# A change to a kernel

A Trainium2 kernel in raw Bass. Each change is traced through the code before it is run; then its result is given, and at the end why.

## The inputs

From the reference program:

~~~python
kernel_name = 'mk_hybrid_d1_jaxref_r8_16f0fa'
~~~

The reference program's inputs, by name, type and shape:

~~~text
L0_attn_a_x: float32 [8, 512, 128]
L0_attn_a_in_proj_w: float32 [512, 128]
L0_attn_a_sel_proj_w: float32 [2072, 128]
L0_attn_a_out_proj_w: float32 [128, 512]
L0_attn_a_A_log: float32 [8]
L0_attn_a_dt_bias: float32 [8]
L0_attn_a_rms_weight: float32 [512]
L0_attn_b_in_proj_w: float32 [384, 128]
L0_attn_b_in_proj_b: float32 [384]
L0_attn_b_out_proj_w: float32 [128, 128]
L0_attn_b_out_proj_b: float32 [128]
L0_ffn_weight: float32 [128, 128]
L0_ffn_alpha: float32 [1]
L0_ffn_bias: float32 [128]
~~~

## The kernel

This version passes the check below. Parts that the changes do not touch are left out, as marked.

~~~python
from contextlib import ExitStack
import numpy as np
import concourse.bass as bass
from concourse import mybir
F32 = mybir.dt.float32
ALU = mybir.AluOpType
ACT = mybir.ActivationFunctionType
AX = mybir.AxisListType
BF16 = mybir.dt.bfloat16
F32R = mybir.dt.float32r
P = 128
NB = 8
NC = 4
NT = NB * NC
H = 8
HH = 4
N = 128
PD = 64
D = 128
UNITS = 2 * NB
AH = 16
# ... lines 22 to 28 stand in the diff
TERNARY = 0.7
TWO_PI = 2.0 * np.pi
# ... lines 31 to 57 left out
ENDING |= {f"{n}{t}" for t in range(4, 8) for n in ("T", "tout")}
ENDING |= {f"{n}{w}{g + at}" for g in range(2) for n in ("", "add") for w, at in (("O", 0), ("F", 2))}
# ... lines 60 to 65 stand in the diff
    for at, emit, ends in pieces:
        if k >= UNITS:
# ... lines 68 to 96 left out
def has_state(c, k):
    return not (isinstance(c, int) and c == NC - 1 and k >= 0)
# ... lines 99 to 119 stand in the diff
               ("sum", 1), ("rec", 1), ("wp", 1), ("w", 1), ("v", 5), ("v", 6), ("v", 7), ("a", 6), ("a", 7), ("h", 6), ("h", 7),
               ("xn", 0), ("xn", 1), ("ao", 2), ("st", 2), ("mv", 2), ("ao", 3), ("st", 3), ("mv", 3),
# ... lines 122 to 128 left out
def pi_parts():
    c1 = 6.28125
    c2 = float(np.float32(np.round((TWO_PI - c1) * 2.0 ** 21) / 2.0 ** 21))
    return c1, c2, float(np.float32(TWO_PI - c1 - c2))
def hybrid_block(nc, x, in_w, sel_w, out_w, a_log, dt_bias, rms_w, qkv_w, qkv_b, ob_w, ob_b, f_w, f_alpha, f_b, out):
    ctx = ExitStack()
    with ctx:
        def sb(name, shape):
            return ctx.enter_context(nc.sbuf_tensor(name, shape, F32))
        def sem(name):
            return ctx.enter_context(nc.semaphore(name))
        def after(eng, s, count):
            if not isinstance(count, int) or count > 0:
                eng.wait_ge(s, count)
# ... lines 143 to 145 left out
        xT_rows = nc.dram_tensor("xT_rows", [NT, D, P], F32, kind="Internal").ap()
# ... lines 147 to 156 left out
        even = sb("even", [P, 2])
        mhalf = sb("mhalf", [P, NB])
        zeros = sb("zeros", [P, P])
        w_sel_hi = ctx.enter_context(nc.sbuf_tensor("w_sel_hi", [P, 2 * H * N], F32R))
        w_sel_lo = ctx.enter_context(nc.sbuf_tensor("w_sel_lo", [P, 2 * H * N], F32R))
        w_in_hi = ctx.enter_context(nc.sbuf_tensor("w_in_hi", [P, H * PD], F32R))
        w_in_lo = ctx.enter_context(nc.sbuf_tensor("w_in_lo", [P, H * PD], F32R))
        w_scal = sb("w_scal", [P, P])
        w_out = sb("w_out", [P, 4, D])
        w_qkv = sb("w_qkv", [P, 3 * D])
        w_of = sb("w_of", [P, 2, D])
        bias3 = ctx.enter_context(nc.sbuf_tensor("bias3", [3, BIAS], BF16))
        ones3 = ctx.enter_context(nc.sbuf_tensor("ones3", [3, P], BF16))
        rms_c = sb("rms_c", [P, 4])
# ... lines 171 to 173 left out
        alpha_c = sb("alpha_c", [P, 1])
        turned = sb("turned", [P, NT * P])
        xnT = turned[:].rearrange("p (j t) -> p j t", t=P)
        scal = sb("scal", [P, NT, 24])
        packed = sb("packed", [P, NT, SC])
# ... lines 179 to 184 left out
        fsm = sb("fsm", [P, 4])
        area = sb("area", [P, 9216])
        x_all = area[:, 0:4096].rearrange("p (j d) -> p j d", d=D)
        sel_raw = area[:, 4096:6144].rearrange("p (r d) -> p r d", d=D)
        scal_raw = area[:, 6144:6272]
        in_raw = area[:, 6272:6784].rearrange("p (r d) -> p r d", d=D)
        out_raw = area[:, 6784:7296]
        qkv_raw = area[:, 7296:7680].rearrange("p (r d) -> p r d", d=D)
        ob_raw = area[:, 7680:7808]
        f_raw = area[:, 7808:7936]
        f_abs = area[:, 7936:8064]
        f_lo = area[:, 8064:8192]
        f_tern = area[:, 8192:8320]
        ks = area[:, 0:1024].rearrange("p (s e) -> p s e", s=NB)
        vals = area[:, 2048:3072].rearrange("p (e r) -> p e r", r=NB)
        vals_last = area[:, 2048:3072].rearrange("p (r e) -> p r e", r=NB)
        xres = area[:, 3072:4096].rearrange("p (s d) -> p s d", s=NB)
        xn = area[:, 4096:5120].rearrange("p (s d) -> p s d", s=NB)
# ... lines 203 to 219 left out
        xt = two("xt", P)
        xt_hi_both = ctx.enter_context(nc.sbuf_tensor("xt_hi", [P, 2, P], F32R))
        xt_lo_both = ctx.enter_context(nc.sbuf_tensor("xt_lo", [P, 2, P], F32R))
        xt_hi, xt_lo = [xt_hi_both[:, k] for k in range(2)], [xt_lo_both[:, k] for k in range(2)]
        sct = two("sct", SC)
# ... lines 225 to 227 left out
        bn, cn = two("bn", HH * N), two("cn", HH * N)
# ... lines 229 to 233 left out
        yT_both = sb("yT", [P, 8 * P])
        yT = [yT_both[:, 0:4 * P], yT_both[:, 4 * P:8 * P]]
        ysq = sb("ysq", [P, 4 * P])
# ... lines 237 to 244 stand in the diff
        wide = [turned[:, 1024 * k:1024 * k + 1024] for k in range(4)] + [prod[:, 0], prod[:, 1]] + arow
        ps = ctx.enter_context(nc.psum_tensor("ps", [P, 8, 512], F32))
        BK_B, BK_C, BK_T, BK_G, BK_Y, BK_F0, BK_M, BK_F1 = range(8)
        BK_F = (BK_F0, BK_F1)
        ld_x = [sem(f"ld_x{c}") for c in range(NC)]
        ld_scal, ld_sel, ld_w, ld_small = sem("ld_scal"), sem("ld_sel"), sem("ld_w"), sem("ld_small")
        ld_bias, bias_in, bias_split = sem("ld_bias"), sem("bias_in"), sem("bias_split")
# ... lines 252 to 258 stand in the diff
        b_pe, c_pe, u_pe, tb_pe, tc_pe, g_pe = (sem(n) for n in ("b_pe", "c_pe", "u_pe", "tb_pe", "tc_pe", "g_pe"))
        y_pe, s_pe, o_pe = sem("y_pe"), sem("s_pe"), sem("o_pe")
        l_dve, m_dve, yi_dve, y_dve = (sem(n) for n in ("l_dve", "m_dve", "yi_dve", "y_dve"))
        s_dve, q_dve, o_dve = (sem(n) for n in ("s_dve", "q_dve", "o_dve"))
        bs_act, c_act, bT_act, cT_act, u_act, ysq_act = (sem(n) for n in ("bs_act", "c_act", "bT_act", "cT_act", "u_act", "ysq_act"))
        band_pool, bn_pool, cn_pool, wu_pool = sem("band_pool"), sem("bn_pool"), sem("cn_pool"), sem("wu_pool")
        f_red, f_prod = sem("f_red"), sem("f_prod")
        fx_in, rows_free, f_pe, f_q, f_T, f_x, f_exp, f_v, f_g, f_n = ([sem(f"{n}{g}") for g in range(2)] for n in (
            "fx_in", "rows_free", "f_pe", "f_q", "f_T", "f_x", "f_exp", "f_v", "f_g", "f_n"))
        tv, ta, tp, tg, out_done = (sem(n) for n in ("end_vector", "end_scalar", "end_tensor", "end_gpsimd", "out_done"))
        block = ctx.enter_context(nc.Block())
        def bank(k):
            return ps[:, k, :]
# ... lines 272 to 275 left out
        bank_of = [7, 6, 7, 6, 7, 5, 7, 5]
        (Z, AZ, EZ, LZ, RZ, DT, ES, LAM, OM, GAM, DEL, V, NLA, ALPHA, BETA, VP, PHI, R1, R2, DEC, SUF, G1, DIF, TMP) = (
            small[:, k, :] for k in range(24))
# ... lines 279 to 281 left out
        def _(sp):
            sp.dma_start(scal_raw, sel_w[2 * H * N + 3 * H - P:2 * H * N + 3 * H, :]).then_inc(ld_scal, 16)
            for c in range(NC):
                sp.dma_start(x_all[:, NB * c:NB * (c + 1), :], x_rows[c]).then_inc(ld_x[c], 16)
            def spread(v, n):
                return v.unsqueeze(0).broadcast_to([P, n])
            smalls = [(dtb[:], spread(dt_bias, H)), (alog[:], spread(a_log, H)),
                      (alpha_c[:], spread(f_alpha, 1))]
            for dst, src in smalls:
# ... lines 291 to 313 stand in the diff
                sp.dma_start(decay_rows[P * k:P * (k + 1), :], rows_sb[:, 1, k, :]).then_inc(rows_stored, 16)
# ... lines 315 to 336 stand in the diff
            with sp.Fori(1, NC - 1) as c:
                for b in range(NB):
# ... lines 339 to 341 left out
            for p in range(4):
                sp.wait_ge(tv, TV["af", p])
                sp.dma_start(out_rows[NC - 1][:, pair(p)], xres[:, pair(p)]).then_inc(out_done, 16)
            sp.wait_ge(out_done, 64)
# ... lines 346 to 352 left out
            return bank([(BK_B, BK_C), (BK_G, BK_Y)][g][use[1] % 2 if use[0] == "KV" else 0])
        def q_bank(g):
# ... lines 355 to 360 stand in the diff
            return row.unsqueeze(2).broadcast_to([P, NB * AH, AD])
        w_bank = [bank(BK_M), bank(BK_T)]
# ... lines 363 to 366 left out
        def _(pool):
# ... lines 368 to 399 left out
            pool.tensor_tensor(bias_row, bias_mid, bias_parts[1], ALU.subtract).then_inc(bias_split, 1)
            pool.wait_ge(bias_split, 4)
            pool.tensor_copy(bias_parts[2], bias_row).then_inc(bias_split, 1)
            pool.wait_ge(pp, PP["T", NC - 1, 1])
            pool.wait_ge(bias_split, 5)
            for g in range(2):
                pool.memset(state[:, 4 * g:4 * g + 4], 0.0).then_inc(rows_free[g], 16)
# ... lines 407 to 410 left out
            def add_b(c, k):
# ... lines 412 to 414 left out
                if has_state(c, k - 2):
                    after(pool, s_pe, n - 1)
# ... lines 417 to 426 stand in the diff
                h, n = k % 2, UNITS * c + k
                pool.wait_ge(c_act, n + 1)
                after(pool, tc_pe, n - 1)
                rotate(cn[h], cc_[h], cs[h]).then_inc(cn_pool, 1)
            def weigh_u(c, k):
# ... lines 432 to 438 stand in the diff
            def rms_root(c, g):
                rr = rr_f[:, half(g)]
                pool.wait_ge(o_dve, NB * c + 4 * g + 4)
                pool.tensor_tensor(rr, oraw[:, half(g), D], eps_rms[:, half(g)], ALU.add).then_inc(f_g[g], 1)
                pool.wait_ge(f_g[g], g_step("ms", c))
                pool.tensor_tensor(rr, rr, mhalf[:, half(g)], ALU.pow).then_inc(f_g[g], 1)
            def ln_root(c, k, g):
                rs = rs_f[:, half(g)]
                pool.wait_ge(f_v[g], v_step(f"var{k}", c))
                pool.tensor_tensor(rs, mv_f[:, half(g), 1], eps_ln[:, half(g)], ALU.add).then_inc(f_g[g], 1)
                pool.tensor_scalar(sh_f[:, half(g)], mv_f[:, half(g), 0], -1.0, 0.0, ALU.mult, ALU.add).then_inc(f_g[g], 1)
# ... lines 450 to 489 left out
            def tick(ins, name):
                nonlocal done
                done += 1
                ins.then_inc(tg, 1)
                assert TG[name] == done, (name, done)
# ... lines 495 to 520 left out
        def _(act):
            def evac(dst, src):
                return act.activation(dst, src, ACT.Copy)
            count = done = 0
            def tick(ins, name=None):
                nonlocal count
                count += 1
# ... lines 528 to 533 stand in the diff
                if c < NC:
# ... lines 535 to 540 left out
                if c >= 1:
                    for g in range(2):
# ... lines 543 to 584 stand in the diff
                after(act, y_pe, 2 * (tile - 2) + 2)
                if has_state(c, k - 4):
                    after(act, wu_pool, 2 * (tile - 2) + 2)
                evac(u_nat[i2], bank(BK_M)).then_inc(u_act, 1)
            def b_turn(c, k, part):
# ... lines 590 to 613 stand in the diff
                h, n = k % 2, UNITS * c + k
                act.wait_ge(tb_pe, n + 1)
                after(act, g_pe, n - 1)
                evac(bT[h], bank(BK_T)).then_inc(bT_act, 1)
            def cT_out(c, k):
# ... lines 619 to 621 left out
                evac(cT[h], bank(BK_T)).then_inc(cT_act, 1)
# ... lines 623 to 628 left out
            def f_T_out(c, t):
                act.wait_ge(f_pe[t % 2], use_done(("T", t), c))
# ... lines 631 to 636 left out
            def f_kv_out(c, q):
                after(act, f_red, 2 * NB * c)
                act.wait_ge(f_pe[q // 2], use_done(("KV", q), c))
                rows = f_bank(("KV", q), c).rearrange("p (s e) -> p s e", s=2)
# ... lines 641 to 656 left out
            def f_softmax_exp(c, g):
                act.wait_ge(f_v[g], v_step("sub", c))
                rows = att[:, 4 * P * g:4 * P * (g + 1)]
# ... lines 660 to 678 left out
            def step(c, k, pieces, first=False, last=False):
# ... lines 680 to 703 left out
                else:
# ... lines 705 to 719 left out
                    at_span(pieces, c, k, 0.765, 0.882, first)
# ... lines 721 to 727 stand in the diff
            c_turn(0, 0, 1)
            u_out(0, 0)
            act.wait_ge(pp, PP["W", 6])
            tick(evac(w_qkv[:], bank(bank_of[6])[:, 0:3 * D]), ("W", 6))
            act.wait_ge(pp, PP["W", 7])
            tick(evac(w_of[:].rearrange("p k d -> p (k d)"), bank(bank_of[7])[:, 0:2 * D]), ("W", 7))
            run_chunks(act, step, pieces)
            for q in range(2, 4):
                rows = f_bank(("KV", q), NC - 1).rearrange("p (s e) -> p s e", s=2)
# ... lines 737 to 754 left out
            for g in range(2):
                act.wait_ge(rows_free[g], 16 * NC)
        @block.vector
        def _(dve):
            count = 0
            def tick(ins, name=None, wait=False):
                nonlocal count
                count += 1
                ins.then_inc(pv, 1)
                if name is not None:
                    assert PV[name] == count, (name, count)
                if wait:
                    dve.wait_ge(pv, count)
# ... lines 768 to 774 stand in the diff
                        last = dve.bn_stats(stats4[:, c, b], x_all[:, NB * c + b, :])
                    tick(last, ("bn", c), wait=True)
# ... lines 777 to 794 stand in the diff
            tick(dve.tensor_tensor(tiles(Z), scal[:, :, 0:8], per_head, ALU.add), None, True)
            tick(dve.scalar_tensor_tensor(AZ, Z, -1.0, Z, ALU.mult, ALU.max), "az")
# ... lines 797 to 802 stand in the diff
            tick(dve.tensor_scalar(OM, LAM, -1.0, 1.0, ALU.mult, ALU.add))
            dve.wait_ge(pa, PA["lz"])
            dve.wait_ge(pv, count)
            tick(dve.tensor_tensor(DT, RZ, LZ, ALU.add), "dt", True)
            dve.wait_ge(pa, PA["a"])
            per_head = a_pos[:].unsqueeze(1).broadcast_to([P, NT, H])
            tick(dve.scalar_tensor_tensor(tiles(NLA), tiles(DT), -1.0, per_head, ALU.mult, ALU.mult), "nla")
            tick(dve.tensor_tensor(tiles(V), tiles(DT), scal[:, :, 16:24], ALU.mult), "v", True)
# ... lines 811 to 821 stand in the diff
            tick(dve.tensor_tensor(BETA, DEL, ALPHA, ALU.mult), "beta")
            dve.wait_ge(pp, PP["phi"])
# ... lines 824 to 830 stand in the diff
            tick(dve.tensor_scalar(R1, PHI, pi32, -pi32, ALU.min, ALU.max), None, True)
            tick(dve.scalar_tensor_tensor(R2, R1, -1.0, R1, ALU.mult, ALU.max), None, True)
            tick(dve.tensor_scalar(R2, R2, -1.0, float(np.pi / 2), ALU.mult, ALU.add), "red")
            dve.wait_ge(pp, PP["shifts"])
            tick(dve.tensor_tensor(G1, GAM, bank(5)[:, 0:NT * H], ALU.add))
            tick(dve.tensor_copy(TMP, bank(5)[:, NT * H:2 * NT * H]), None, True)
            dve.wait_ge(pa, PA["suf"])
            tick(dve.tensor_tensor(packed[:, :, SW:SW + H], tiles(G1), tiles(SUF), ALU.mult))
            tick(dve.tensor_tensor(DIF, GAM, TMP, ALU.subtract), None, True)
            pairs = packed[:, :, BAND:BAND + 2 * H].rearrange("p j (h k) -> p j h k", k=2)
# ... lines 841 to 858 stand in the diff
                dve.wait_ge(band_pool, n + 1)
                after(dve, m_dve, n - 1)
                dve.tensor_tensor_scan(lmat[h], arow[i2][:, HH * P * h:HH * P * (h + 1)], band[h], 0.0,
                                       ALU.mult, ALU.add).then_inc(l_dve, 1)
# ... lines 863 to 868 left out
            def y_of(c, k, inter):
                h, i2, n = k % 2, (k // 2) % 2, UNITS * c + k
# ... lines 871 to 874 left out
                if inter:
                    dve.wait_ge(drow_in[i2], 32 * (NB // 2 * c + k // 4 + 1))
# ... lines 877 to 879 left out
                    dve.tensor_tensor(dst, bank(BK_Y)[:, 0:2 * P], yinter[:], ALU.add).then_inc(y_dve, 1)
                else:
                    dve.tensor_copy(dst, bank(BK_Y)[:, 0:2 * P]).then_inc(y_dve, 1)
            def state_of(c, k):
                h, i2, n = k % 2, (k // 2) % 2, UNITS * c + k
                b = (k // 2) % NB
                st = state[:, b, HH * PD * h:HH * PD * (h + 1)].rearrange("p (h q) -> p h q", q=PD)
                dve.wait_ge(s_pe, n + 1)
# ... lines 888 to 894 stand in the diff
                tile = NB * c + b
                dve.wait_ge(ysq_act, tile + 1)
                after(dve, o_pe, tile)
                dve.tensor_reduce(ysum[:], ysq[:].rearrange("p (t j) -> p t j", j=4), AX.X, ALU.add).then_inc(q_dve, 1)
# ... lines 899 to 917 left out
            def f_add(c, what):
                g = what[1] % 2
                dve.wait_ge(f_pe[g], use_done(what, c))
                rows = xres[:, half(g), :].rearrange("p j d -> p (j d)")
# ... lines 922 to 979 left out
            def step(c, k, pieces, first=False, last=False):
# ... lines 981 to 998 left out
                else:
# ... lines 1000 to 1012 left out
                    at_span(pieces, c, k, 0.52, 0.92, first)
# ... lines 1014 to 1029 stand in the diff
                nonlocal done
                done += 1
# ... lines 1032 to 1042 left out
            def shift_of(g):
                rows = att_s[:, half(g)]
# ... lines 1045 to 1048 left out
            def weights_into(dst, g, at, n):
                rows = q_bank(g)[:, AH * NB * at:AH * NB * (at + n)].rearrange("p (s h r) -> p s h r", s=n, r=NB)
                return dve.tensor_tensor(dst.rearrange("p s (r h) -> p s h r", r=NB), rows,
                                         asum[:, 4 * g + at:4 * g + at + n].unsqueeze(3).broadcast_to([P, n, AH, NB]), ALU.mult)
            def weights(g):
# ... lines 1054 to 1058 left out
                own = w_bank[g].rearrange("p (s x) -> p s x", s=4)
# ... lines 1060 to 1065 left out
            def values_of(s):
                dve.wait_ge(tv, TV["w", s // 4])
                row = w_bank[s // 4][:, AH * NB * (s % 4):AH * NB * (s % 4 + 1)]
# ... lines 1069 to 1073 left out
            def add_to_x(p, src, of, name):
                dve.wait_ge(tp, TP[of, p])
                rows = xres[:, pair(p), :].rearrange("p j d -> p (j d)")
# ... lines 1077 to 1138 left out
        def _(pe):
            count = 0
            def tick(ins, name):
                nonlocal count
                count += 1
                ins.then_inc(pp, 1)
                assert PP[name] == count, (name, count)
            def turn(k, src, into=0):
                for q, s in enumerate(src):
                    last = pe.transpose(bank(k)[:, into + P * q:into + P * q + P], s, ident[:])
                return last
# ... lines 1150 to 1154 left out
            tick(turn(0, [scal_raw]), "scal_w")
            pe.wait_ge(pv, PV["bn", 0])
# ... lines 1157 to 1162 stand in the diff
                        pe.wait_ge(pv if g else pa, (PV if g else PA)["xn", c, g])
                        after(pe, pa, PA["T", c - 1, g] if c else 0)
                        tick(turn(1 + g, [xn_pro[c % 2][:, 4 * g + q, :] for q in range(4)]), ("T", c, g))
                if c >= 1:
                    for g in range(2):
                        pe.wait_ge(pa, PA["T", c - 1, g])
                        after(pe, pv, PV["scal", c - 2, g] if c >= 2 else 0)
                        for q in range(4):
# ... lines 1171 to 1191 stand in the diff
            pe.matmul(bank(0)[:, col], upto[:], V, start=True, stop=False)
            tick(pe.matmul(bank(0)[:, col], ones[:], VP, start=False, stop=True), "phi")
            pe.matmul(bank(1)[:, col], upto[:], NLA, start=True, stop=True)
            pe.matmul(bank(2)[:, col], later[:], NLA, start=True, stop=True)
# ... lines 1196 to 1202 stand in the diff
            pe.wait_ge(pv, PV["beta"])
# ... lines 1204 to 1212 stand in the diff
                pe.matmul(out, xt_lo[i2], hi, start=False, stop=True).then_inc(signal, 1)
            def project_u(c, k):
                tile = NB * c + k // 2
                pe.wait_ge(xl_dve, tile + 1)
# ... lines 1217 to 1219 left out
            def project_b(c, k):
                h, i2, n = k % 2, (k // 2) % 2, UNITS * c + k
                pe.wait_ge(xl_dve, NB * c + k // 2 + 1)
                after(pe, bs_act, n)
                at = HH * N * h
                three_passes(i2, bank(BK_B), w_sel_hi[:, at:at + HH * N], w_sel_lo[:, at:at + HH * N], b_pe)
            def project_c(c, k):
                h, i2, n = k % 2, (k // 2) % 2, UNITS * c + k
                pe.wait_ge(xl_dve, NB * c + k // 2 + 1)
                after(pe, c_act, n)
                at = HH * N * (2 + h)
# ... lines 1231 to 1252 left out
            def outputs(c, k, inter):
                h, i2, n = k % 2, (k // 2) % 2, UNITS * c + k
# ... lines 1255 to 1349 left out
            def step(c, k, pieces, first=False, last=False):
# ... lines 1351 to 1376 left out
                else:
# ... lines 1378 to 1396 left out
                    if ok(k):
                        scores(c, k)
# ... lines 1399 to 1408 stand in the diff
            done = 0
            def end_tick(ins, name):
# ... lines 1411 to 1414 left out
            def add_rows(p, s, n):
# ... lines 1416 to 1419 left out
                at = P * (s % 2)
# ... lines 1421 to 1486 left out
~~~

## The check

Each version is built for the chip and then run in the instruction-level simulator with its race detector on. The run must end, and the outputs must be finite and agree with the reference within bounds. A version can fail by a data race, a semaphore race, a deadlock, NaN or inf, wrong values, a read of memory that it has not written, or a refusal by the build. The simulator fills memory that was never written with NaN and refuses most reads of bytes that still belong to an earlier tile.

## Change 1, to the kernel above

~~~diff
--- before.py
+++ after.py
@@ -22,7 +22,6 @@
 AD = D // AH
 BIAS_Q, BIAS_KV, BIAS_F, BIAS_O = 0, 4 * D, 8 * D, 12 * D
 BIAS = 16 * D
-BIAS_IN = 5 * D
 SC = 48
 COS, SIN, BAND, SW, CD = 0, 8, 16, 32, 40
 EPS_LN, EPS_RMS = 1e-5, 1e-6
@@ -60,6 +59,8 @@
 def place(pieces, name, emit):
     pieces.append((PLACE[name], emit, name in ENDING))
     pieces.sort(key=lambda piece: piece[0] % UNITS)
+def first_chunk(c):
+    return isinstance(c, int) and c == 0
 def in_ending(c):
     return isinstance(c, int) and c == NC - 1
 def at_span(pieces, c, k, low, high, first):
@@ -99,21 +100,21 @@
 def numbered(steps):
     return {name: at + 1 for at, name in enumerate(steps) if name is not None}
 PA = numbered(["scal_w"] + [n for c in range(NC + 1) for n in
-                            ([("xn", c, 0)] if c < NC else []) + ([("T", c - 1, 0), ("T", c - 1, 1)] if c else [])] +
-              ["abs", "a", ("W", 0), ("W", 1), "ez", "es", "lz", "alpha", "dec", "suf", "cd", ("W", 2), "rows_a", "rows",
-               "sin", "packed"] + [("W", g) for g in (3, 4, 6, 7)])
-PA["xnT"] = PA["T", NC - 1, 1]
-PV = numbered(["even"] + [n for c in range(NC + 1) for n in
-                          ([("bn", c), ("aggr", c)] if c < NC else []) + ([("xn", c - 1, 1)] if c else [])] +
-              [("scal", c, g) for c in range(NC) for g in range(2)] +
-              [None, "az"] + [None] * 5 + ["dt", "nla", "v", None, None, "vp", ("lo", 0), None, None, "beta"] +
-              [None] * 7 + ["red", None, None, None, None, None, "packed", ("lo", 1), ("lo", 2), None, None,
-                            ("lo", 3), ("lo", 4), None, None, "tern", "w_out"])
+                            ([("xn", c, 0)] if c < NC else []) + ([("T", c - 1, 0), ("T", c - 1, 1)] if c else []) +
+                            ([("W", c - 3)] if c >= 3 else [])] +
+              ["abs", "a", ("W", 2), ("W", 3), "ez", "es", "lz", ("W", 4), "alpha", "dec", "suf", "cd", "rows_a", "rows",
+               "sin", "packed", ("W", 6), ("W", 7)])
+PV = numbered(["even"] + [n for c in range(NC + 2) for n in
+                          ([("bn", c), ("aggr", c)] if c < NC else []) + ([("xn", c - 1, 1)] if 1 <= c <= NC else []) +
+                          ([("lo", c - 4)] if c >= 4 else []) + ([("scal", c - 2, 0), ("scal", c - 2, 1)] if c >= 2 else [])] +
+              [None, "az", None, None, ("lo", 2), None, None, None, "dt", "nla", "v", None, None, "vp", ("lo", 3), None, None, "beta"] +
+              [None, None, "phi_read"] + [None] * 4 + ["red", None, None, None, None, None, "packed", None, None,
+                            ("lo", 4), None, None, "tern", "w_out"])
 PV["scal"] = PV["scal", NC - 1, 1]
 PP = numbered(["scal_w"] + [n for c in range(NC + 1) for n in
                             ([("T", c, 0), ("T", c, 1)] if c < NC else []) +
-                            ([("scal", c - 1, 0), ("scal", c - 1, 1)] if c else [])] +
-              [("W", 0), ("W", 1), "phi", "cums", ("W", 2), "rows", "shifts"] + [("W", g) for g in range(3, 8)])
+                            ([("scal", c - 1, 0), ("scal", c - 1, 1)] if c else []) + ([("W", c - 2)] if 2 <= c <= 3 else [])] +
+              [("W", 2), ("W", 3), ("W", 4), "phi", "cums", "rows", "shifts"] + [("W", g) for g in range(5, 8)])
 TV = numbered([("q", 0), ("q", 1), ("s", 0), ("q", 2), ("s", 1), ("s", 2), ("s", 3), ("max", 0), ("sub", 0), ("q", 4), ("s", 4),
                ("sum", 0), ("rec", 0), ("wp", 0), ("w", 0), ("v", 0), ("v", 1), ("q", 5), ("s", 5), ("q", 6), ("s", 6), ("s", 7),
                ("max", 1), ("sub", 1), ("ao", 0), ("st", 0), ("mv", 0), ("ao", 1), ("st", 1), ("mv", 1),
@@ -237,8 +238,8 @@
         ysum = sb("ysum", [P, P])
         state = sb("state", [P, NB, H * PD])
         xn_pro = [state[:, 2 * k:2 * k + 2].rearrange("p a (b d) -> p (a b) d", d=D) for k in range(2)]
-        bias_row, bias_mid = state[0:1, 4:6].rearrange("o a b -> o (a b)")[:, 0:BIAS_IN], state[0:1, 6:8].rearrange("o a b -> o (a b)")[:, 0:BIAS_IN]
-        bias_parts = [yT_both[0:1, 320 * k:320 * k + BIAS_IN // 2].bitcast(BF16) for k in range(3)]
+        bias_row, bias_mid = state[0:5, 4, 0:D], state[0:5, 5, 0:D]
+        bias_parts = [yT_both[0:5, D * k:D * k + D // 2].bitcast(BF16) for k in range(3)]
         oraw = sb("oraw", [P, NB, 132])
         q_last = sb("q_last", [P, 2, D])
         w_last = sb("w_last", [P, 3, AH * NB])
@@ -252,7 +253,7 @@
         consts = sem("consts")
         pv, pg, pa, pp = sem("pro_vector"), sem("pro_gpsimd"), sem("pro_scalar"), sem("pro_tensor")
         rows_stored = sem("rows_stored")
-        xT_stored, xh_act, xl_dve = sem("xT_stored"), sem("xh_act"), sem("xl_dve")
+        xT_first, xT_stored, xh_act, xl_dve = sem("xT_first"), sem("xT_stored"), sem("xh_act"), sem("xl_dve")
         packed_done = sem("packed_done")
         xt_in, sct_in = [sem("xt_in0"), sem("xt_in1")], [sem("sct_in0"), sem("sct_in1")]
         arow_in, drow_in = [sem("arow_in0"), sem("arow_in1")], [sem("drow_in0"), sem("drow_in1")]
@@ -291,23 +292,31 @@
                 sp.dma_start(dst, src).then_inc(ld_small, 16)
             with nc.allow_non_contiguous_dma("four columns of weights"):
                 sp.dma_start(rms_c[:], rms_w.rearrange("(j p) -> p j", p=P)).then_inc(ld_small, 16)
-            sp.dma_start(bias_row[:, 0:3 * D], qkv_b.unsqueeze(0)).then_inc(ld_bias, 16)
-            sp.dma_start(bias_row[:, 3 * D:4 * D], f_b.unsqueeze(0)).then_inc(ld_bias, 16)
-            sp.dma_start(bias_row[:, 4 * D:5 * D], ob_b.unsqueeze(0)).then_inc(ld_bias, 16)
+            sp.dma_start(bias_row[0:3], qkv_b.rearrange("(r d) -> r d", d=D)).then_inc(ld_bias, 16)
+            sp.dma_start(bias_row[3:4], f_b.unsqueeze(0)).then_inc(ld_bias, 16)
+            sp.dma_start(bias_row[4:5], ob_b.unsqueeze(0)).then_inc(ld_bias, 16)
             for j in range(2):
                 sp.dma_start(sel_raw[N // 2 * j:N // 2 * (j + 1)],
                              sel_w[0:2 * H * N, :].rearrange("(r p j) d -> j p r d", j=2, p=N // 2)[j]).then_inc(ld_sel, 16)
             for dst, src in [(in_raw, in_w.rearrange("(r p) d -> p r d", p=P)), (out_raw, out_w),
                              (qkv_raw, qkv_w.rearrange("(r p) d -> p r d", p=P)), (ob_raw, ob_w), (f_raw, f_w)]:
                 sp.dma_start(dst, src).then_inc(ld_w, 16)
-            for c in range(NC):
+            def store_turned(c):
                 sp.wait_ge(pa, PA["T", c, 1])
-                sp.dma_start(xT_rows[NB * c:NB * (c + 1)].rearrange("j d t -> d j t"), xnT[:, NB * c:NB * (c + 1), :]).then_inc(xT_stored, 16)
+                sp.dma_start(xT_rows[NB * c:NB * (c + 1)].rearrange("j d t -> d j t"),
+                             xnT[:, NB * c:NB * (c + 1), :]).then_inc(xT_stored if c else xT_first, 16)
+            store_turned(0)
+            store_turned(1)
+            sp.wait_ge(xT_first, 16)
+            for b in range(2):
+                sp.dma_start(xt[b], xT_rows[b]).then_inc(xt_in[b], 16)
+            store_turned(2)
+            store_turned(3)
             sp.wait_ge(bias_split, 5)
             for k, part in enumerate(bias_parts):
-                for at, src, n in ((BIAS_Q, 0, 1), (BIAS_KV, D, 2), (BIAS_F, 3 * D, 1), (BIAS_O, 4 * D, 1)):
-                    sp.dma_start(bias3[k:k + 1, at:at + 4 * D].rearrange("o (r d) -> o r d", d=n * D),
-                                 part[:, src:src + n * D].unsqueeze(1).broadcast_to([1, 4 // n, n * D])).then_inc(bias_in, 16)
+                for at, n, j, row in ((BIAS_Q, 1, 0, 0), (BIAS_KV, 2, 0, 1), (BIAS_KV, 2, 1, 2), (BIAS_F, 1, 0, 3), (BIAS_O, 1, 0, 4)):
+                    sp.dma_start(bias3[k:k + 1, at:at + 4 * D].rearrange("o (r n d) -> o r n d", n=n, d=D)[:, :, j],
+                                 part[row:row + 1].unsqueeze(1).broadcast_to([1, 4 // n, D])).then_inc(bias_in, 16)
             sp.wait_ge(pa, PA["rows"])
             for k in range(2):
                 sp.dma_start(alpha_rows[P * k:P * (k + 1), :], rows_sb[:, 0, k, :]).then_inc(rows_stored, 16)
@@ -315,22 +324,22 @@
             def tile_loads(c, b):
                 i2 = b % 2
                 tile = NB * c + b
-                after(sp, xl_dve, tile - 1)
-                sp.dma_start(xt[i2], xT_rows[tile]).then_inc(xt_in[i2], 16)
+                if not (first_chunk(c) and b < 2):
+                    after(sp, xl_dve, tile - 1)
+                    sp.dma_start(xt[i2], xT_rows[tile]).then_inc(xt_in[i2], 16)
                 after(sp, l_dve, 2 * (tile - 2) + 2)
                 sp.dma_start(arow[i2], alpha_of_tile[tile].unsqueeze(0)
                              .broadcast_to([P, H * P])).then_inc(arow_in[i2], 16)
                 after(sp, y_dve, 2 * (tile - 2) + 2)
                 if has_state(c, 2 * (b - 2)):
                     after(sp, s_dve, 2 * (tile - 2) + 2)
-                sp.dma_start(sct[i2], packed[:, tile, :]).then_inc(sct_in[i2], 16)
+                if not first_chunk(c):
+                    sp.dma_start(sct[i2], packed[:, tile, :]).then_inc(sct_in[i2], 16)
                 rows = decay_of_tile[tile]
                 for k in range(2):
                     sp.dma_start(drow[i2][64 * k:64 * k + 64].rearrange("p (r t) -> p r t", t=P),
                                  rows[k].unsqueeze(0).broadcast_to([64, 4, P])).then_inc(drow_in[i2], 16)
-            sp.wait_ge(pv, PV["packed"])
-            sp.wait_ge(pa, PA["packed"])
-            sp.wait_ge(xT_stored, 16 * NC)
+            sp.wait_ge(xT_stored, 16 * (NC - 1))
             sp.wait_ge(rows_stored, 64)
             for b in range(NB):
                 tile_loads(0, b)
@@ -355,6 +364,14 @@
             return bank(BK_F[g])
         def by_row(a):
             return a.rearrange("p (r e) -> p r e", r=NB)
+        def scalars(c, k):
+            return packed[:, k // 2] if first_chunk(c) else sct[(k // 2) % 2]
+        def scalars_ready(eng, c, k):
+            if not first_chunk(c):
+                eng.wait_ge(sct_in[(k // 2) % 2], 16 * (NB // 2 * (c - 1) + k // 4 + 1))
+            elif k == 0:
+                eng.wait_ge(pv, PV["packed"])
+                eng.wait_ge(pa, PA["packed"])
         def query_of(row):
             return row.unsqueeze(1).broadcast_to([P, NB, D])
         def weights_of(row):
@@ -417,10 +434,10 @@
                 rotate(bn[h], bc[h], bs[h]).then_inc(bn_pool, 1)
             def band_of(c, k):
                 h, i2, n = k % 2, (k // 2) % 2, UNITS * c + k
-                pool.wait_ge(sct_in[i2], 16 * (NB // 2 * c + k // 4 + 1))
+                scalars_ready(pool, c, k)
                 after(pool, l_dve, n - 1)
                 mask = bandm[:].rearrange("p (a k) -> p a k", k=2).unsqueeze(1).broadcast_to([P, HH, P // 2, 2])
-                vals = sct[i2][:, BAND + 2 * HH * h:BAND + 2 * HH * (h + 1)].rearrange("p (h k) -> p h k", k=2)
+                vals = scalars(c, k)[:, BAND + 2 * HH * h:BAND + 2 * HH * (h + 1)].rearrange("p (h k) -> p h k", k=2)
                 pool.tensor_tensor(band[h].rearrange("p (h a k) -> p h a k", h=HH, k=2), mask,
                                   vals.unsqueeze(2).broadcast_to([P, HH, P // 2, 2]), ALU.mult).then_inc(band_pool, 1)
             def add_c(c, k):
@@ -432,7 +449,9 @@
                 h, i2, n = k % 2, (k // 2) % 2, UNITS * c + k
                 pool.wait_ge(u_act, NB * c + k // 2 + 1)
                 after(pool, s_pe, n - 1)
-                w = sct[i2][:, SW + HH * h:SW + HH * h + HH].unsqueeze(2).broadcast_to([P, HH, PD])
+                if first_chunk(c):
+                    scalars_ready(pool, c, k)
+                w = scalars(c, k)[:, SW + HH * h:SW + HH * h + HH].unsqueeze(2).broadcast_to([P, HH, PD])
                 pool.tensor_tensor(wu[h].rearrange("p (h q) -> p h q", q=PD),
                                    u_nat[i2][:, HH * PD * h:HH * PD * (h + 1)].rearrange("p (h q) -> p h q", q=PD),
                                    w, ALU.mult).then_inc(wu_pool, 1)
@@ -528,6 +547,13 @@
                 ins.then_inc(pa, 1)
                 if name is not None:
                     assert PA[name] == count, (name, count)
+            def high_part(g):
+                act.wait_ge(pp, PP["W", g])
+                tick(evac(w_sel_hi[:, 512 * g:512 * g + 512] if g < 4 else w_in_hi[:], bank(bank_of[g])), ("W", g))
+            def x_high(c, b):
+                act.wait_ge(xt_in[b % 2], 16 * (NB // 2 * c + b // 2 + 1))
+                after(act, c_pe, 2 * (NB * c + b) - 2)
+                evac(xt_hi[b % 2], xt[b % 2]).then_inc(xh_act, 1)
             act.wait_ge(pp, PP["scal_w"])
             tick(evac(w_scal[:], bank(0)[:, 0:P]), "scal_w")
             for c in range(NC + 1):
@@ -543,42 +569,34 @@
                         act.wait_ge(pp, PP["T", c - 1, g])
                         at = NB * (c - 1) + 4 * g
                         tick(evac(xnT[:, at:at + 4, :].rearrange("p j t -> p (j t)"), bank(1 + g)), ("T", c - 1, g))
-            assert PA["xnT"] == count
+                if c >= 3:
+                    high_part(c - 3)
             act.wait_ge(ld_w, 80)
             tick(act.activation(f_abs, f_raw, ACT.Abs, accum_out=fsm[:, 0:1]), "abs")
             act.wait_ge(ld_small, 64)
             tick(act.activation(a_pos[:], alog[:], ACT.Exp), "a")
-            for g in range(2):
-                act.wait_ge(pp, PP["W", g])
-                tick(evac(w_sel_hi[:, 512 * g:512 * g + 512], bank(bank_of[g])), ("W", g))
+            high_part(2)
+            high_part(3)
             act.wait_ge(pv, PV["az"])
             tick(act.activation(EZ, AZ, ACT.Exp, scale=-1.0), "ez")
             act.wait_ge(pv, PV["scal"])
             tick(act.activation(tiles(ES), scal[:, :, 8:16], ACT.Exp, scale=-1.0), "es")
             act.wait_ge(pa, PA["ez"])
             tick(act.activation(LZ, EZ, ACT.Ln, bias=1.0), "lz")
+            high_part(4)
+            x_high(0, 0)
             act.wait_ge(pv, PV["nla"])
             tick(act.activation(ALPHA, NLA, ACT.Exp), "alpha")
             act.wait_ge(pp, PP["cums"])
             tick(act.activation(DEC, bank(1)[:, 0:NT * H], ACT.Exp), "dec")
             tick(act.activation(SUF, bank(2)[:, 0:NT * H], ACT.Exp), "suf")
             tick(act.activation(packed[:, :, CD:CD + H], tiles(bank(3)[:, 0:NT * H]), ACT.Exp), "cd")
-            act.wait_ge(pp, PP["W", 2])
-            tick(evac(w_sel_hi[:, 1024:1536], bank(bank_of[2])), ("W", 2))
             act.wait_ge(pp, PP["rows"])
             tick(evac(rows_sb[:, 0, :, 1:P], bank(4)[:, 0:2 * P].rearrange("p (k t) -> p k t", k=2)[:, :, 1:P]), "rows_a")
             tick(evac(rows_sb[:, 1, :, :], bank(4)[:, 2 * P:4 * P].rearrange("p (k t) -> p k t", k=2)), "rows")
             act.wait_ge(pv, PV["red"])
             tick(act.activation(packed[:, :, SIN:SIN + H], tiles(R1), ACT.Sin), "sin")
             tick(act.activation(packed[:, :, COS:COS + H], tiles(R2), ACT.Sin), "packed")
-            act.wait_ge(pp, PP["W", 3])
-            tick(evac(w_sel_hi[:, 1536:2048], bank(bank_of[3])), ("W", 3))
-            act.wait_ge(pp, PP["W", 4])
-            tick(evac(w_in_hi[:], bank(bank_of[4])), ("W", 4))
-            def x_high(c, b):
-                act.wait_ge(xt_in[b % 2], 16 * (NB // 2 * c + b // 2 + 1))
-                after(act, c_pe, 2 * (NB * c + b) - 2)
-                evac(xt_hi[b % 2], xt[b % 2]).then_inc(xh_act, 1)
             def u_out(c, k):
                 i2, tile = (k // 2) % 2, NB * c + k // 2
                 act.wait_ge(u_pe, tile + 1)
@@ -590,24 +608,24 @@
                 h, i2, n = k % 2, (k // 2) % 2, UNITS * c + k
                 if part == 0:
                     act.wait_ge(b_pe, n + 1)
-                    act.wait_ge(sct_in[i2], 16 * (NB // 2 * c + k // 4 + 1))
+                    scalars_ready(act, c, k)
                     after(act, bn_pool, n - 1)
                 for q in (2 * part, 2 * part + 1):
                     for dst, at in ((bc, COS), (bs, SIN)):
                         last = act.activation(dst[h][:, N * q:N * q + N], bank(BK_B)[:, N * q:N * q + N], ACT.Copy,
-                                              scale=sct[i2][:, at + HH * h + q:at + HH * h + q + 1])
+                                              scale=scalars(c, k)[:, at + HH * h + q:at + HH * h + q + 1])
                 if part == 1:
                     last.then_inc(bs_act, 1)
             def c_turn(c, k, part):
                 h, i2, n = k % 2, (k // 2) % 2, UNITS * c + k
                 if part == 0:
                     act.wait_ge(c_pe, n + 1)
-                    act.wait_ge(sct_in[i2], 16 * (NB // 2 * c + k // 4 + 1))
+                    scalars_ready(act, c, k)
                     after(act, cn_pool, n - 1)
                 for q in (2 * part, 2 * part + 1):
                     for dst, at in ((cc_, COS), (cs, SIN)):
                         last = act.activation(dst[h][:, N * q:N * q + N], bank(BK_C)[:, N * q:N * q + N], ACT.Copy,
-                                              scale=sct[i2][:, at + HH * h + q:at + HH * h + q + 1])
+                                              scale=scalars(c, k)[:, at + HH * h + q:at + HH * h + q + 1])
                 if part == 1:
                     last.then_inc(c_act, 1)
             def bT_out(c, k):
@@ -721,7 +739,8 @@
                     if ok(k + 1, 1):
                         c_turn(c, k + 1, 1)
                     at_span(pieces, c, k, 0.882, 1, first)
-            x_high(0, 0)
+            act.wait_ge(xT_first, 16)
+            act.wait_ge(xT_stored, 16 * (NC - 1))
             b_turn(0, 0, 0)
             b_turn(0, 0, 1)
             c_turn(0, 0, 0)
@@ -768,7 +787,11 @@
             dve.memset(rows_sb[:, 0, :, 0:1], 0.0)
             dve.wait_ge(consts, 3)
             tick(dve.tensor_reduce(even[:], ident[:].rearrange("p (a k) -> p k a", k=2), AX.X, ALU.add), "even")
-            for c in range(NC + 1):
+            def low_part(g):
+                dve.wait_ge(pa, PA["W", g])
+                hi, lo = (w_sel_hi[:, 512 * g:512 * g + 512], w_sel_lo[:, 512 * g:512 * g + 512]) if g < 4 else (w_in_hi[:], w_in_lo[:])
+                tick(dve.tensor_tensor(lo, bank(bank_of[g]), hi.bitcast(F32), ALU.subtract), ("lo", g))
+            for c in range(NC + 2):
                 if c < NC:
                     dve.wait_ge(ld_x[c], 16)
                     for b in range(NB):
@@ -777,18 +800,21 @@
                     for b in range(NB):
                         last = dve.bn_aggr(mv4[:, c, b], stats4[:, c, b])
                     tick(last, ("aggr", c))
-                if c >= 1:
+                if 1 <= c <= NC:
                     dve.wait_ge(pg, 4 * c)
                     after(dve, pp, PP["T", c - 3, 1] if c >= 3 else 0)
                     for b in range(NB // 2, NB):
                         last = dve.tensor_scalar(xn_pro[(c - 1) % 2][:, b], x_all[:, NB * (c - 1) + b, :],
                                                  mv4[:, c - 1, b, 0:1], rstd4[:, c - 1, b:b + 1], ALU.subtract, ALU.mult)
                     tick(last, ("xn", c - 1, 1))
-            for c in range(NC):
-                for g in range(2):
-                    dve.wait_ge(pp, PP["scal", c, g])
-                    tick(dve.tensor_copy(scal[:, NB * c + 4 * g:NB * c + 4 * g + 4, :],
-                                         bank(3 + g).rearrange("p (j e) -> p j e", e=P)[:, :, P - 24:P]), ("scal", c, g))
+                if c >= 4:
+                    low_part(c - 4)
+                if c >= 2:
+                    for g in range(2):
+                        dve.wait_ge(pp, PP["scal", c - 2, g])
+                        at = NB * (c - 2) + 4 * g
+                        tick(dve.tensor_copy(scal[:, at:at + 4, :],
+                                             bank(3 + g).rearrange("p (j e) -> p j e", e=P)[:, :, P - 24:P]), ("scal", c - 2, g))
             dve.wait_ge(ld_small, 64)
             dve.wait_ge(pv, PV["scal"])
             per_head = dtb[:].unsqueeze(1).broadcast_to([P, NT, H])
@@ -797,6 +823,7 @@
             tick(dve.tensor_scalar(RZ, Z, 0.0, None, ALU.max))
             W = NB * H
             tick(dve.memset(VP[:, 0:W], 0.0))
+            low_part(2)
             dve.wait_ge(pa, PA["es"])
             tick(dve.tensor_scalar(TMP, ES, 1.0, None, ALU.add), None, True)
             tick(dve.reciprocal(LAM, TMP), None, True)
@@ -811,11 +838,7 @@
             for c in range(1, NC):
                 tick(dve.tensor_tensor(VP[:, W * c:W * (c + 1)], VP[:, W * (c - 1):W * c], V[:, W * (c - 1):W * c], ALU.add),
                      "vp" if c == NC - 1 else None, True)
-            def low_part(g):
-                dve.wait_ge(pa, PA["W", g])
-                hi, lo = (w_sel_hi[:, 512 * g:512 * g + 512], w_sel_lo[:, 512 * g:512 * g + 512]) if g < 4 else (w_in_hi[:], w_in_lo[:])
-                tick(dve.tensor_tensor(lo, bank(bank_of[g]), hi.bitcast(F32), ALU.subtract), ("lo", g))
-            low_part(0)
+            low_part(3)
             tick(dve.tensor_tensor(GAM, LAM, DT, ALU.mult))
             tick(dve.tensor_tensor(DEL, OM, DT, ALU.mult), None, True)
             dve.wait_ge(pa, PA["alpha"])
@@ -824,7 +847,7 @@
             c1, c2, c3 = pi_parts()
             tick(dve.tensor_scalar(R1, bank(0)[:, 0:NT * H], 1.0 / TWO_PI, ROUND, ALU.mult, ALU.add), None, True)
             tick(dve.tensor_scalar(R1, R1, -ROUND, None, ALU.add), None, True)
-            tick(dve.scalar_tensor_tensor(PHI, R1, -c1, bank(0)[:, 0:NT * H], ALU.mult, ALU.add), None, True)
+            tick(dve.scalar_tensor_tensor(PHI, R1, -c1, bank(0)[:, 0:NT * H], ALU.mult, ALU.add), "phi_read", True)
             tick(dve.scalar_tensor_tensor(R2, R1, -c2, PHI, ALU.mult, ALU.add), None, True)
             tick(dve.scalar_tensor_tensor(PHI, R1, -c3, R2, ALU.mult, ALU.add), None, True)
             pi32 = float(np.nextafter(np.float32(np.pi), np.float32(0)))
@@ -841,18 +864,24 @@
             for k in range(2):
                 tick(dve.scalar_tensor_tensor(pairs[:, :, :, k], tiles(DIF), even[:, k:k + 1], tiles(TMP), ALU.mult, ALU.add),
                      "packed" if k == 1 else None)
-            low_part(1)
-            low_part(2)
             dve.wait_ge(pa, PA["cd"])
             tick(dve.tensor_scalar(fsm[:, 1:2], bank(3)[:, NT * H:NT * H + 1], 1.0 / (D * D), TERNARY, ALU.mult, ALU.mult), None, True)
             tick(dve.tensor_scalar(fsm[:, 2:3], fsm[:, 1:2], -1.0, None, ALU.mult))
-            low_part(3)
             low_part(4)
-            for g in range(2):
-                dve.wait_ge(rows_free[g], 16)
             def x_low(c, b):
                 dve.wait_ge(xh_act, NB * c + b + 1)
                 dve.tensor_tensor(xt_lo[b % 2], xt[b % 2], xt_hi[b % 2].bitcast(F32), ALU.subtract).then_inc(xl_dve, 1)
+            x_low(0, 0)
+            dve.wait_ge(pv, PV["lo", 4] - 1)
+            tick(dve.tensor_scalar(f_abs, f_raw, fsm[:, 1:2], alpha_c[:, 0:1], ALU.is_gt, ALU.mult))
+            tick(dve.tensor_scalar(f_lo, f_raw, fsm[:, 2:3], alpha_c[:, 0:1], ALU.is_lt, ALU.mult), None, True)
+            tick(dve.tensor_tensor(f_tern, f_abs, f_lo, ALU.subtract), "tern")
+            dve.wait_ge(pp, PP["W", 5])
+            for j in range(4):
+                last = dve.tensor_scalar(w_out[:, j], bank(bank_of[5])[:, P * j:P * j + P], rms_c[:, j:j + 1], float(np.sqrt(H * PD)), ALU.mult, ALU.mult)
+            tick(last, "w_out")
+            for g in range(2):
+                dve.wait_ge(rows_free[g], 16)
             def scan(c, k):
                 h, i2, n = k % 2, (k // 2) % 2, UNITS * c + k
                 dve.wait_ge(arow_in[i2], 16 * (NB // 2 * c + k // 4 + 1))
@@ -888,7 +917,7 @@
                 dve.wait_ge(y_pe, n + 1)
                 own = bank(BK_G).rearrange("p (h q) -> p h q", q=N)[:, :, 0:PD]
                 for q in range(HH):
-                    last = dve.scalar_tensor_tensor(st[:, q], st[:, q], sct[i2][:, CD + HH * h + q:CD + HH * h + q + 1], own[:, q],
+                    last = dve.scalar_tensor_tensor(st[:, q], st[:, q], scalars(c, k)[:, CD + HH * h + q:CD + HH * h + q + 1], own[:, q],
                                                     ALU.mult, ALU.add)
                 last.then_inc(s_dve, 1)
             def y_sum(c, b):
@@ -1014,16 +1043,7 @@
                     if ok(k - 3):
                         o_out(c, (k - 3) // 2)
                     at_span(pieces, c, k, 0.92, 1, first)
-            x_low(0, 0)
             scan(0, 0)
-            dve.wait_ge(pv, PV["lo", 3] - 1)
-            tick(dve.tensor_scalar(f_abs, f_raw, fsm[:, 1:2], alpha_c[:, 0:1], ALU.is_gt, ALU.mult))
-            tick(dve.tensor_scalar(f_lo, f_raw, fsm[:, 2:3], alpha_c[:, 0:1], ALU.is_lt, ALU.mult), None, True)
-            tick(dve.tensor_tensor(f_tern, f_abs, f_lo, ALU.subtract), "tern")
-            dve.wait_ge(pp, PP["W", 5])
-            for j in range(4):
-                last = dve.tensor_scalar(w_out[:, j], bank(bank_of[5])[:, P * j:P * j + P], rms_c[:, j:j + 1], float(np.sqrt(H * PD)), ALU.mult, ALU.mult)
-            tick(last, "w_out")
             run_chunks(dve, step, pieces)
             done = 0
             def end_tick(ins, name):
@@ -1157,6 +1177,16 @@
             keep_warm(WARM_STATS, 5)
             pe.wait_ge(pg, 4)
             keep_warm(WARM_NORM, 5)
+            groups = [[sel_raw[:, 4 * g + q, :] for q in range(4)] for g in range(4)]
+            groups += [[in_raw[:, q, :] for q in range(4)], [out_raw[:, P * q:P * q + P] for q in range(4)],
+                       [qkv_raw[:, q, :] for q in range(3)], [ob_raw, f_tern]]
+            col, total = slice(0, NT * H), NT * H
+            freed = {2: ("lo", 0), 3: ("lo", 1), 4: ("lo", 2), 5: "packed", 6: ("lo", 4), 7: "w_out"}
+            def turn_weights(g):
+                pe.wait_ge(ld_sel if g < 4 else ld_w, 32 if g < 4 else 80)
+                if g >= 2:
+                    pe.wait_ge(pv, PV[freed[g]])
+                tick(turn(bank_of[g], groups[g]), ("W", g))
             for c in range(NC + 1):
                 if c < NC:
                     for g in range(2):
@@ -1171,21 +1201,14 @@
                             last = pe.matmul(bank(3 + g)[:, P * q:P * q + P], xnT[:, NB * (c - 1) + 4 * g + q, :], w_scal[:],
                                              start=True, stop=True)
                         tick(last, ("scal", c - 1, g))
-            groups = [[sel_raw[:, 4 * g + q, :] for q in range(4)] for g in range(4)]
-            groups += [[in_raw[:, q, :] for q in range(4)], [out_raw[:, P * q:P * q + P] for q in range(4)],
-                       [qkv_raw[:, q, :] for q in range(3)], [ob_raw, f_tern]]
-            col, total = slice(0, NT * H), NT * H
-            freed = {2: ("lo", 0), 3: ("lo", 1), 4: ("lo", 2), 5: "packed", 6: ("lo", 4), 7: "w_out"}
-            def turn_weights(g):
-                pe.wait_ge(ld_sel if g < 4 else ld_w, 32 if g < 4 else 80)
-                if g >= 2:
-                    pe.wait_ge(pv, PV[freed[g]])
-                tick(turn(bank_of[g], groups[g]), ("W", g))
-            for g in range(2):
+                if 2 <= c <= 3:
+                    turn_weights(c - 2)
+            for g in range(2, 4):
                 turn_weights(g)
             pe.wait_ge(consts, 3)
             pe.wait_ge(pv, PV["az"])
             keep_warm(WARM_SCALARS, 5)
+            turn_weights(4)
             pe.wait_ge(pv, PV["dt"])
             keep_warm(WARM_ANGLE, 5)
             pe.wait_ge(pv, PV["vp"])
@@ -1196,7 +1219,6 @@
             pe.matmul(bank(3)[:, col], ones[:], NLA, start=True, stop=True)
             pe.wait_ge(pa, PA["abs"])
             tick(pe.matmul(bank(3)[:, total:total + 1], ones[:], fsm[:, 0:1], start=True, stop=True), "cums")
-            turn_weights(2)
             pe.wait_ge(pa, PA["dec"])
             turn(4, [ALPHA[:, 0:P], ALPHA[:, P:2 * P]])
             tick(turn(4, [DEC[:, 0:P], DEC[:, P:2 * P]], 2 * P), "rows")
@@ -1204,9 +1226,8 @@
             pe.matmul(bank(5)[:, col], shift[:], DEL, start=True, stop=False)
             pe.matmul(bank(5)[:, 0:total - NB * H], carry[:], DEL[:, NB * H:total], start=False, stop=True)
             tick(pe.matmul(bank(5)[:, total:2 * total], shift[:], BETA, start=True, stop=True), "shifts")
-            for g in range(3, 5):
-                turn_weights(g)
-            pe.wait_ge(pv, PV["lo", 4])
+            pe.wait_ge(pv, PV["phi_read"])
+            pe.wait_ge(pa, PA["cd"])
             def three_passes(i2, out, hi, lo, signal):
                 pe.matmul(out, xt_hi[i2], hi, start=True, stop=False)
                 pe.matmul(out, xt_hi[i2], lo, start=False, stop=False)
@@ -1399,10 +1420,11 @@
                     at_span(pieces, c, k, 0.905, 1, first)
             project_b(0, 0)
             project_c(0, 0)
+            pe.wait_ge(pv, PV["lo", 4])
             project_u(0, 0)
             for g in range(5, 8):
                 turn_weights(g)
-            pe.wait_ge(bias_in, 192)
+            pe.wait_ge(bias_in, 240)
             pe.wait_ge(pa, PA["W", 7])
             pe.wait_ge(pv, PV["w_out"])
             run_chunks(pe, step, pieces)
~~~

### Trace

**1. Diff inventory, in order.**
- `BIAS_IN` is dropped. `first_chunk(c)` is added.
- `PA`, `PV`, `PP` are renumbered: W and lo groups and scalar copies move earlier, and `phi_read` is new.
- The bias staging becomes five rows in `state[0:5,4]`, `state[0:5,5]` and `yT_both[0:5,...]`.
- `xT_first` is new. SP loads `xt[0]`, `xt[1]` early. The bias fan-out is now 15 DMAs.
- `tile_loads` skips the first two `xt` loads, and every `sct` load of chunk 0.
- `scalars` and `scalars_ready` choose `packed` or `sct`. Pool, ACT and DVE readers use them.
- ACT, DVE and PE move W/lo work on banks 6 and 7 into the statistics loop. `x_low`, tern and w_out move too.
- PE replaces one `lo 4` wait by `phi_read` and `cd`. `bias_in` is now 240.

**2. Tick numbering.** DVE after the scalar copies issues Z, az, RZ, memset, lo2, TMP, LAM, OM, dt. The list gives None, az, None, None, lo2, three None, dt, so it agrees. After lo3 come GAM, DEL, beta, then R1, R1, phi_read, four more ops, red, which matches. After red come G1, TMP, SW, DIF, one pair, packed, then two `fsm`, lo4, two None, tern, w_out. PA puts W0 and W1 at c=3 and 4, then abs, a, W2, W3, ez, es, lz, W4. PP puts W0 and W1 at c=2 and 3. The asserts hold.

**3. Do the engines cycle in the prologue?** PE at c=2 does T(2), scal(1), W0. scal(1) waits `PV["scal",0]`, which DVE issues in trip 2 after xn(1,1). DVE trip 4 runs `low_part(0)`, needing ACT's W0 in ACT trip 3, after T(2,1). PE issues T(2,1) and W0 before it waits xn(3,1), and DVE issues xn(3,1) before `low_part(0)`. Trip 5 needs W1 from ACT trip 4, then scal(3) from PE c=4. Later, PE's W4 waits lo2, DVE's lo2 waits ACT's W2, and ACT reaches W4 only after lz. DVE's dt comes after lo2 and waits lz. No ring appears.

**4. Banks.** Groups 0 to 4 use 7,6,7,6,7. W2 waits lo0, W3 waits lo1, W4 waits lo2. `project_b(0,0)` writes bank 0, whose last printed phi read is `phi_read`. `project_c(0,0)` writes bank 1, read for `dec` before `cd` on ACT, a strict FIFO by the Trainium skill's PSUM page. `project_u` takes bank 6 after lo4, hence after lo3. W5 takes bank 5 after `packed`. W7 waits `w_out`. All printed bank conflicts close.

**5. Operands of the early projections.** b uses group 0 and c uses columns 1024, group 2. `phi_read` is numbered after lo0 to lo3, so both halves are in place. u uses `w_in`, covered by `PV["lo",4]`. `xl_dve` reaches 1 after `x_low(0,0)`, which follows `xh_act`, which follows `xt_in[0]` at 16. SP issues that load after `xT_first` reaches 16, so the DRAM row has landed.

**6. Bias.** Three parts with five DMAs give 15·16 = 240. KV: 4·128 splits as r=2, n=2, so source and destination are both [1,2,128]. `xn_pro` covers `state` rows 0 to 3, disjoint from 4 and 5. Pool's memsets wait `bias_split` 5.

**7. Semaphore counts for `sct`.** Chunk 0 loads none, so `NB // 2 * (c - 1) + k // 4 + 1` gives 16 for c=1, k=0 and k=3, and 32 for k=4. That matches two buffers with four loads each per chunk.

**8. What of units outside 0..15?** `state_of` takes `b = (k // 2) % NB`, a wrap useless for k in 0..15. `has_state` exempts `k >= 0` only in the last chunk, so negative k there stands for the chunk before. `step` has `first` and `last`, with guards such as `ok(k - 3)` and `ok(k + 1, 1)`. The floor arithmetic fits: `drow_in` for c=1, k=-1 waits 32·(4-1+1) = 128, four loads of two DMAs, exactly tile 7. The bodies of `run_chunks` and most of `step` are left out, so that the calls run this way is an inference from these lines.

**9. Look-ahead side.** c_turn(0, 16): `first_chunk(0)` holds, and `packed[:, 16 // 2]` is tile 8, the correct tile of chunk 1. The `k == 0` wait was met earlier on the same engine. This side is right.

**10. Look-behind side.** For c=1, k=-1 (chunk 0's unit 15), `first_chunk(c)` is false: c is the loop register. `scalars` returns `sct[(-1 // 2) % 2] = sct[1]`. Formerly `sct[1]` held tile 7. Now `if not first_chunk(c): sp.dma_start(sct[i2], ...)` skipped every load of chunk 0. Does chunk 1's load arrive first? For b=1, tile 9, SP waits `after(sp, s_dve, 2 * (tile - 2) + 2)` = 16, and `s_dve` becomes 16 only when `state_of` for unit 15 has finished. So `sct[1]` cannot have been written when `state_of(1, -1)` reads its CD columns as the decay scalar.

**11. Does a wait or other writer help?** `state_of` has no `sct_in` wait printed, and `sct` comes from `two("sct", SC)`, with no alias shown. `weigh_u(1, -1)` on Pool would read SW columns of `sct[1]` the same way, with no wait outside the first chunk. k=-2 falls in the same buffer. Those bytes are the unwritten fill, NaN, which would multiply into `state` and then flow to y of later chunks.

**12. Remaining places.** `sct` reloads in chunk 1 stay behind `y_dve` and `s_dve`, so no overwrite race arises. Tile 2's `xt[0]` load waits `xl_dve` 1, after both readers of `xt[0]`. The dropped SP waits on packed matter only for loads gated by `y_dve` counts well past it.

**13. Weighing.** Prologue order, banks and counts close. The open fault is the chunk boundary: the selector goes by the loop's c and not by the tile, so the tail of chunk 0, processed under c=1, reads an `sct` slot no DMA has filled. It would be certain on every schedule if the tail runs in the next body, as the wrap and the negative-k arithmetic indicate. The forecast is a read of never-written memory, whose visible form may be NaN.

Verdict before the run: it reads memory that it has not written, or goes out of bounds (chance of passing: 22 in 100).

### Result

The version read memory that it had not written, or went out of bounds.

~~~text
RuntimeError: Attempt to read data for sbuf tensor sct (id: 55) accessed memory that's uninitialized
~~~

## Trying a fix

Steps 8 and 10 found it: `sct` (id 55) is the tensor that `scalars` picks under a register `c`, and chunk 0 loaded neither of its slots for tail units such as k = -1. A repair must load tiles 6 and 7, recount `sct_in`, and make `weigh_u`, `state_of` and the next load wait.

~~~diff
--- before.py
+++ after.py
@@ -335,4 +335,6 @@
                     after(sp, s_dve, 2 * (tile - 2) + 2)
                 if not first_chunk(c):
+                    sp.wait_ge(sct_in[i2], 16 * (NB // 2 * c + b // 2 - 3))
+                if not (first_chunk(c) and b < NB - 2):
                     sp.dma_start(sct[i2], packed[:, tile, :]).then_inc(sct_in[i2], 16)
                 rows = decay_of_tile[tile]
@@ -369,5 +371,5 @@
         def scalars_ready(eng, c, k):
             if not first_chunk(c):
-                eng.wait_ge(sct_in[(k // 2) % 2], 16 * (NB // 2 * (c - 1) + k // 4 + 1))
+                eng.wait_ge(sct_in[(k // 2) % 2], 16 * (NB // 2 * c + k // 4 - 2))
             elif k == 0:
                 eng.wait_ge(pv, PV["packed"])
@@ -450,6 +452,5 @@
                 pool.wait_ge(u_act, NB * c + k // 2 + 1)
                 after(pool, s_pe, n - 1)
-                if first_chunk(c):
-                    scalars_ready(pool, c, k)
+                scalars_ready(pool, c, k)
                 w = scalars(c, k)[:, SW + HH * h:SW + HH * h + HH].unsqueeze(2).broadcast_to([P, HH, PD])
                 pool.tensor_tensor(wu[h].rearrange("p (h q) -> p h q", q=PD),
@@ -916,4 +917,5 @@
                 dve.wait_ge(s_pe, n + 1)
                 dve.wait_ge(y_pe, n + 1)
+                scalars_ready(dve, c, k)
                 own = bank(BK_G).rearrange("p (h q) -> p h q", q=N)[:, :, 0:PD]
                 for q in range(HH):
~~~

Each slot gets one load in chunk 0. The wait is then 16 for c=1, k=-1 and 32 for k=0, and 80 for c=2, k=-1, which match the loads. The SP wait orders tile 6's write before tile 8's even if nobody reads tile 6 under c=1. The new waits also cover tile 8 when its band came from `packed`. Left-out step bodies could hide a deeper tail or another early-load fault, but a pass is likelier. Chance of passing: 80 in 100.

The patched version passed the check.

The run confirms counts, waits and loads together, on the simulator and not on a chip; no hunk was tested alone. The patch cures the fault and gives up two of chunk 0's eight skipped `sct` loads. "must load tiles 6 and 7" guesses at left-out bodies: no printed line shows tile 6 read under c=1, and k=-1 and k=-2 need only tile 7.

## Why change 1 failed

The deciding rule is the check's: memory that was never written may as a rule not be read. Before the change, chunk 0 loaded `sct` for every tile, so the slot that its last units read under the next c had been filled, and `band_of`, `b_turn` and `c_turn` waited for each load. By the code a chip (not run) would be harmed too, since whatever lay in `sct[1]` would scale `u_nat` in `weigh_u(1, -1)`, and the product goes into the state.

The trace in hindsight. The forecast was right. Steps 8 and 10 decided it, and both hold. Steps 8 and 9 rested on the left-out `run_chunks` and `step` bodies, and step 8 said so; the pass fits that reading without proving how deep the tail goes. Step 11 left open whether `two("sct", SC)` hid another writer, and the message settles that some `sct` bytes were unwritten. It names neither the reading instruction nor the slot, so that `state_of` or `weigh_u` read `sct[1]` at k = -1 or -2 stays an inference from the printed lines. It also found `state_of` and `weigh_u` without an `sct_in` wait there; the patched version has both wait. Step 13's NaN did not appear: the read itself was refused.

To carry over. When a change skips a buffer's loads for the first loop trip and picks the source by the loop variable, check the pipelined tail that runs in the next trip with negative indices: which buffer it selects, and which load fills that buffer first.
